# A change to a kernel

A Trainium2 kernel in raw Bass. Each change is traced through the code before it is run; then its result is given, and at the end why.

## The inputs

From the reference program:

~~~python
kernel_name = 'mk_prb_d1_jaxref_r8_6170c3'
~~~

The reference program's inputs, by name, type and shape:

~~~text
L0_attn_x: float32 [4, 1024, 128]
L0_attn_w_attn: float32 [128, 2056]
L0_attn_w_proj: float32 [1024, 128]
L0_attn_ln_w: float32 [64]
L0_ffn_ln_g: float32 [128]
L0_ffn_ln_b: float32 [128]
L0_ffn_Wr: float32 [128, 7]
L0_ffn_W1: float32 [7, 128, 512]
L0_ffn_W3: float32 [7, 128, 512]
L0_ffn_W2: float32 [7, 512, 128]
L0_ffn_W1s: float32 [128, 512]
L0_ffn_W3s: float32 [128, 512]
L0_ffn_W2s: float32 [512, 128]
~~~

## The kernel

This version passes the check below. Parts that the changes do not touch are left out, as marked.

~~~python
import math
from contextlib import ExitStack
import numpy as np
import concourse.bass as bass
from concourse import mybir
from concourse.alu_op_type import AluOpType as ALU
B, T, C = 4, 1024, 128
NB = 8
NBLK = B * NB
KVH = 8
HD = 64
NE = 7
# ... lines 13 to 20 left out
C_TOK, C_SEL, NCONST = 2640, 2672, 2736
PAIRS, NA, BATCH, HS = ((0, 1), (2, 3), (6, 7)), 8, 5, 130
# ... lines 23 to 25 left out
ORDER = (0, 2, 1, 3)
STEPS = ((1, 1), (1, 2), (0, 0), (1, 0), (2, 0), (2, 1), (3, 0), (3, 1), (3, 2), (3, 3))
DIAGONAL, LATER = [STEPS.index((w, 0)) for w in range(4)], [k for k, step in enumerate(STEPS) if step[1]]
SEARCHED = DIAGONAL[:1] + LATER
# ... lines 30 to 61 stand in the diff
def spread(rows):
    items = [(at + by * a + then * b, o, kind, a, b) for o, (kind, at, by, then, na, nb) in enumerate(rows)
             for a in range(na) for b in range(nb)]
    return [(kind, a, b) for _, _, kind, a, b in sorted(items)]
class Passed:
    def __init__(self, engine):
        self.engine, self.at = engine, {}
    def wait_ge(self, sem, value):
        if self.at.get(sem.name, 0) < value:
            self.engine.wait_ge(sem, value)
            self.at[sem.name] = value
def pair_of(s):
    p, k = divmod(s, 10)
# ... lines 75 to 77 left out
def valued(s):
    p, k = divmod(s, 10)
# ... lines 80 to 85 left out
def wanted(kind, i, p):
    if kind in ("k", "v", "swapk", "keys"):
        return p % 2 == 0 and p > 0
    if kind in ("wp", "ss", "scales", "roots", "spread", "tops", "rows"):
# ... lines 90 to 95 stand in the diff
        return p > 0
    if kind in ("decay", "select"):
        return p > 0 or i > 1
    return True
# ... lines 100 to 102 left out
    for kind, ticks in more:
        items += [(T0 + at, len(table), kind, c, 0) for c, at in enumerate(ticks)]
    return [(t, kind, p, i) for t, _, kind, p, i in sorted(items)]
def job_of(kind, p, i):
    if kind in ("k", "v", "swapk", "keys", "wp", "ss", "scales", "roots", "spread", "tops", "rows"):
        return kind, p // 2, i
    if kind in ("xe", "up", "down", "weights", "combine"):
        return kind, EXPERT_PAIRS.index(p), i
    return kind, p, i
PE_JOBS = [(t, job_of(kind, p, i)) for t, kind, p, i in agenda(PE_AT)]
FIRST = [(kind, 0, a) for kind, a, b in spread(PE_FIRST) if kind in ("q", "k", "v")]
FLIPS = ("xe", "ss")
# ... lines 115 to 118 left out
    bank, before, last = {}, {}, {}
# ... lines 120 to 123 left out
    for n, (job, banks) in enumerate(order):
# ... lines 125 to 129 left out
        before[job] = [(last.get(b), b) for b in banks]
# ... lines 131 to 134 left out
def block_program(nc, x, w_qkv, w_gate, wvT, w_proj, ln_w2, ln_g, ln_b, wr, w1, w3, w2, w1s, w3s, w2s, const,
# ... lines 136 to 139 left out
    v, s, te, g, sy = nc.vector, nc.scalar, nc.tensor, nc.gpsimd, nc.sync
# ... lines 141 to 144 left out
    H_d = nc.dram_tensor("H_d", (B * KVH * NB, 128), f32, kind="Internal").ap()
    ctx = ExitStack()
    with ctx:
# ... lines 148 to 151 left out
        def sems(names):
            return [sem(n) for n in names.split()]
# ... lines 154 to 157 left out
        K_ = sb("consts", NCONST)
        ident, utri, ustr, ones = (K_[:, o:o + 128] for o in (C_ID, C_UT, C_US, C_ONE))
        acc = sb("acc", NBLK * C)
        XT = sb("XT", NBLK * 128)
        W = sb("W", 2048)
        Wp = sb("Wp", 1024)
        GB = sb("GB", 2)
        WR = sb("WR", 16)
# ... lines 166 to 171 left out
        SM = sb("SM", 1024)
        SQ = [sb(f"SQ{i}", 1024) for i in range(2)]
        MR = sb("MR", 256)
# ... lines 175 to 181 stand in the diff
            def take(n):
                a = at[0]
                at[0] += n
                assert at[0] <= NU, at
                return U[:, a:a + n]
            return take
        take = carve(0)
        RAWq, SWPq, RAWk = (take(1024) for _ in range(3))
# ... lines 190 to 196 stand in the diff
        D = [take(384) for _ in range(3)]
        Y = [take(1024) for _ in range(4)]
# ... lines 199 to 205 stand in the diff
        XET, YE = take(384), take(384)
# ... lines 207 to 216 stand in the diff
        GT = [take(2048) for _ in range(2)]
        SIL = [take(512) for _ in range(2)]
        Z0 = GT[1][:, 0:7 * HS].rearrange("p (a c) -> p a c", c=HS)
# ... lines 220 to 230 stand in the diff
        s_g = [sem(f"s_g{i}") for i in range(2)]
        s_rb = [sem(f"s_rb{i}") for i in range(2)]
# ... lines 233 to 251 stand in the diff
            p, k, w, _, i, _ = pair_of(s)
            if i:
                return a_so, 6 * p + sum(n > 0 for _, n in STEPS[:k + 1])
            return (g_dw if w in HEAVY[p] else a_sd), weighed(p, w)
# ... lines 256 to 258 left out
        def read_out(job):
            kind, i = job[0], job[1]
            if kind == "score":
# ... lines 262 to 264 left out
                return (a_sh if w in HEAVY[p] else v_t), weighed(p, w)
            if kind == "q":
                return v_q, 2 * i + job[2] + 1
            if kind == "k":
                return v_k, 2 * i + job[2] + 1
            if kind == "v":
                return a_v, 2 * i + job[2] + 1
            if kind == "ss":
# ... lines 273 to 278 stand in the diff
                n = job[2]
                return (a_esilu, 4 * i + n + 1) if n < 4 else (v_eg, 4 * i + n - 3)
            return a_ye, i + 1
        x_v = x.rearrange("b (k p) c -> b p k c", p=128)
        out_v = out.rearrange("b (k p) c -> b p k c", p=128)
        acc_v = acc[:, :].rearrange("p (b k c) -> p b k c", b=B, k=NB)
        xe_z = xe_d.rearrange("(a p) c -> p a c", p=128)
        ye_z = ye_d.rearrange("(a p) c -> p a c", p=128)
        ye_v = ye_d.rearrange("(b k p) c -> b p k c", b=B, p=128)
# ... lines 288 to 294 stand in the diff
        PRUN = P[5][:, :].rearrange("p (a t) -> p a t", a=2)
        ZT_v = ZT.rearrange("p (b x n) -> p x n b", x=4, n=8)[:, 0]
        RT_v = RT.rearrange("p (b x n) -> p x n b", x=8, n=4)[:, 0]
# ... lines 298 to 307 left out
        def _(eng):
            sp = Passed(eng)
            sy.dma_start(acc_v[:, 0], x_v[0]).then_inc(s_x[0], 16)
            sy.dma_start(K_[:, 0:C_COS], const[:, 0:C_COS]).then_inc(s_c, 16)
            sy.dma_start(WR[:, 0:7], wr).then_inc(s_w, 16)
            sy.dma_start(WR[:, 8:16], w_gate).then_inc(s_w, 16)
            sy.dma_start(GB[:, 0:1], ln_g).then_inc(s_w, 16)
            sy.dma_start(GB[:, 1:2], ln_b).then_inc(s_w, 16)
            sy.dma_start(acc_v[:, 1], x_v[1]).then_inc(s_x[1], 16)
            sy.dma_start(W1S, w1s).then_inc(s_ws, 16)
            sy.dma_start(W3S, w3s).then_inc(s_ws, 16)
            sy.dma_start(W2S.rearrange("p (c n) -> p c n", c=4),
                         w2s.rearrange("(c p) n -> p c n", p=128)).then_inc(s_ws, 16)
            sy.dma_start(acc_v[:, 2], x_v[2]).then_inc(s_x[2], 16)
            sy.dma_start(acc_v[:, 3], x_v[3]).then_inc(s_x[3], 16)
            sy.dma_start(W4[:, :, 0:384], w_qkv).then_inc(s_wp, 16)
            sy.dma_start(wv_.rearrange("p (u n) -> p u n", u=4), wvT).then_inc(s_wp, 16)
# ... lines 325 to 386 left out
            def rows(u):
# ... lines 388 to 393 left out
            def store_roots(u):
                sp.wait_ge(v_rr, u + 1)
# ... lines 396 to 398 left out
                sy.dma_start(R_d[128 * (u % 2):128 * (u % 2) + 128], RR).then_inc(s_rd, 16)
            def spread_roots(u):
                sp.wait_ge(s_rd, 16 * (u + 1))
                sp.wait_ge(p_ss, u + 1)
                for i in range(2):
                    for hd in range(2):
                        sy.dma_start(SQ[i][64 * hd:64 * hd + 64, :].rearrange("p (m q) -> p m q", m=4),
                                     R_v[u % 2, 2 * i + hd].partition_broadcast(64)).then_inc(s_rb[i], 16)
            def place(kind, u, i):
                if kind == "swapq":
                    swap_q(u)
                elif kind == "swapk":
                    swap_k(u)
                elif kind == "keys":
                    copy_keys(u)
                elif kind == "row":
                    load_decay_row(u)
                elif kind == "tops":
                    store_tops(u)
                elif kind == "rows":
                    rows(u)
                elif kind == "roots":
                    store_roots(u)
                elif kind == "spread":
# ... lines 423 to 428 stand in the diff
                    sy.dma_start(YO[:, 1024 * u:1024 * u + 1024].rearrange("p (k c) -> p k c", c=128), ye_v[u]).then_inc(s_yo[u], 16)
# ... lines 430 to 435 stand in the diff
            for _, kind, p, i in agenda(SP_AT, [("load", LOAD_AT), ("store", STORE_AT)]):
                place(*(job_of(kind, p, i) if kind not in ("load", "store") else (kind, p, 0)))
            sp.wait_ge(s_z, 48)
            sp.wait_ge(s_hd, 32)
            sp.wait_ge(s_zy, 64)
            sp.wait_ge(s_ye, 48 * NE)
            sp.wait_ge(s_out, 16 * 8)
            sp.wait_ge(s_sc, 16 * 64)
            sp.wait_ge(s_k, 32 * 16)
            sp.wait_ge(s_rd, 16 * 16)
            sp.wait_ge(s_md, 16 * 16)
# ... lines 447 to 450 left out
        def _(eng):
            pe = Passed(eng)
            def bank_of(job):
                for last, b in BEFORE[job]:
# ... lines 455 to 462 stand in the diff
            def flip(to, src):
                return te.transpose(to, src, ident)
            def product(to, weights, moving, start=True, stop=True):
                for lo in (0, 64):
                    mm = te.matmul(to[lo:lo + 64], weights[:, lo:lo + 64], moving, start=start, stop=stop)
                return mm
            def setup(kind, a, b):
                if kind == "xt":
                    pe.wait_ge(s_c, 16)
                    pe.wait_ge(v_xc, a + 1)
                    pe.wait_ge(a_xt, 2 * a + b)
                    for q in range(4):
                        o = 512 * b + 128 * q
                        tr = te.transpose(P[6][:, 128 * q:128 * q + 128], XC[a % 2][:, o:o + 128], ident)
                    tr.then_inc(p_xt, 1)
                elif kind == "gate":
                    pe.wait_ge(s_w, 64)
                    pe.wait_ge(a_xt, 2 * a + b + 1)
                    for k in range(NB * a + 4 * b, NB * a + 4 * b + 4):
                        mm = te.matmul(P[5][:, 8 * k:8 * k + 8], XT[:, 128 * k:128 * k + 128], WR[:, 8:16],
                                       start=True, stop=True)
                    if b == 1:
                        mm.then_inc(p_gate, 1)
                elif kind == "ht":
# ... lines 487 to 491 left out
                    for q in range(4):
                        tr = te.transpose(P[7][:, 128 * q:128 * q + 128], hn_v[:, NB * a + 4 * b + q, 0:128], ident)
                    tr.then_inc(p_ht, 1)
                elif kind == "rt":
                    pe.wait_ge(a_ht, 2 * a + b + 1)
# ... lines 497 to 503 stand in the diff
                elif kind == "up":
                    i, par = 4 * a + b, b % 2
                    pe.wait_ge(a_ht, a + 1)
                    pe.wait_ge(s_ws, 48)
                    pe.wait_ge(a_silu, i - 1)
                    te.matmul(P[2 * par][:, :], W1S[:, 128 * b:128 * b + 128], hT[:, 512 * a:512 * a + 512],
                              start=True, stop=True).then_inc(p_ca, 1)
                    pe.wait_ge(v_gt, i - 1)
                    te.matmul(P[2 * par + 1][:, :], W3S[:, 128 * b:128 * b + 128], hT[:, 512 * a:512 * a + 512],
                              start=True, stop=True).then_inc(p_cb, 1)
                elif kind == "down":
                    pe.wait_ge(v_add, a)
                    for q in range(2 * b, 2 * b + 2):
                        for f in range(4):
                            pe.wait_ge(v_gt, 4 * a + f + 1)
                            mm = te.matmul(P[4][:, 128 * q:128 * q + 128],
                                           GT[a % 2][:, 512 * f + 128 * q:512 * f + 128 * q + 128],
                                           W2S[:, 128 * f:128 * f + 128], start=f == 0, stop=f == 3)
                    if b == 1:
                        mm.then_inc(p_sd, 1)
                elif kind == "wv":
                    pe.wait_ge(s_wp, 96)
                    for hh in range(2):
# ... lines 527 to 531 left out
                        for u in range(4):
                            mm = te.matmul(P[6 + hh][:, 64 * u:64 * u + 64], wv_[half, 128 * u:128 * u + 128],
                                           K_[half, C_H:C_H + 64], start=True, stop=True)
                        mm.then_inc(p_wv, 1)
                elif kind == "wpe":
# ... lines 537 to 540 left out
                    for hh in range(2):
                        mm = te.matmul(P[6 + a][64 * hh:64 * hh + 64, :], HLm[half, :], wp_v[half, hh],
# ... lines 543 to 563 left out
            def side(job):
                kind = job[0]
                if kind in ("q", "k"):
# ... lines 567 to 569 left out
                    pb = bank_of(job)
                    pe.wait_ge(s_wp, 96)
                    pe.wait_ge(a_xt, 2 * b + 2)
                    mm = product(pb[:, :], W[:, w:w + 128], XT[:, o:o + 512], start=True, stop=True)
                    mm.then_inc(p_q if kind == "q" else p_k, 1)
                elif kind == "v":
                    u, half = job[1:]
                    b, w = u // 4, 512 * (u % 4) + 384
                    pb = bank_of(job)
                    pe.wait_ge(a_xt, 2 * b + 2)
                    pe.wait_ge(a_wv, 2)
                    for q in range(4):
                        o = 1024 * b + 512 * half + 128 * q
                        mm = product(pb[:, 128 * q:128 * q + 128], XT[:, o:o + 128], W[:, w:w + 128], start=True, stop=True)
                    mm.then_inc(p_v, 1)
                elif kind == "ss":
                    u = job[1]
                    pb = bank_of(job)
                    pe.wait_ge(a_sq, 2 * u + 2)
                    pe.wait_ge(s_ct, 16)
                    for i in range(2):
                        for m in range(4):
                            mm = te.matmul(pb[32 * m:32 * m + 32, 0:256], K_[:, C_SEL + 32 * i:C_SEL + 32 * i + 32],
                                           SQ[i][:, 256 * m:256 * m + 256], start=i == 0, stop=i == 1)
                    mm.then_inc(p_ss, 1)
                elif kind == "wp":
                    u, half = job[1:]
                    h = 2 * u % 8
                    pb = bank_of(job)
                    pe.wait_ge(g_n, 2 * u + 2)
                    for q in range(4):
                        o = 512 * half + 128 * q
                        for pp in range(2):
# ... lines 603 to 608 stand in the diff
                    pe.wait_ge(s_xe, 16 * (e + 1))
                    for q in range(3):
                        tr = flip(pb[:, 128 * q:128 * q + 128], XE[e % 2][:, HS * q:HS * q + 128])
                    tr.then_inc(p_xe, 1)
                elif kind == "up":
                    e, n = job[1:]
                    w, f = n // 4, n % 4
                    pb = bank_of(job)
                    pe.wait_ge(a_xet, e + 1)
                    pe.wait_ge(s_ew, 48 * (e + 1))
                    product(pb[:, 0:384], EW[w][:, 128 * f:128 * f + 128], XET, start=True, stop=True).then_inc(p_up, 1)
                else:
                    e = job[1]
                    pb = bank_of(job)
                    for q in range(3):
                        for f in range(4):
                            pe.wait_ge(v_eg, 4 * e + f + 1)
                            mm = product(pb[:, 128 * q:128 * q + 128], GTe[:, 384 * f + 128 * q:384 * f + 128 * q + 128],
                                           EW[2][:, 128 * f:128 * f + 128], start=f == 0, stop=f == 3)
                    mm.then_inc(p_dn, 1)
            def scores(s):
                p, k, w, m, i, blocks = pair_of(s)
                u, ki = p // 2, p % 2
                pe.wait_ge(g_q, 2 * p + m // 2 + 1)
                pe.wait_ge(s_k, 32 * (u + 1))
                bank_of(("score", s))
                first = BANK["score", s]
                for n, j in enumerate(blocks):
                    for hd in range(2):
                        bank = P[first + hd]
                        rows = slice(64 * hd, 64 * hd + 64)
                        lo = 128 if i == 0 and n == 1 else 0
                        mm = te.matmul(bank[:, 256 * n:256 * n + 256 - lo],
                                       Kt[u % 2][(ki + hd) % 2][rows, 128 * j:128 * j + 128],
                                       Qt[p % 2][m // 2][rows, 256 * (m % 2) + lo:256 * (m % 2) + 256],
                                       start=True, stop=True)
                        if n == 1:
                            mm.then_inc(p_s, 1)
            def values(at):
                s = at - at % 10 + TAKEN[at % 10]
                p, k, w, m, i, blocks = pair_of(s)
                un, u, hu = 4 * p + w, p // 2, p % 2
                c = 256 * (w % 2)
                turns = taken_of(w, False)
# ... lines 653 to 659 stand in the diff
                    pe.wait_ge(a_v, 2 * u + m // 2 + 1)
                else:
                    pe.wait_ge(a_v, 2 * u + (2 * m - 1) // 4 + 1)
                pe.wait_ge(*squared(s))
                for n, j in enumerate(blocks):
                    for hd in range(2):
# ... lines 666 to 668 left out
                        mm = te.matmul(P[4][64 * hd:64 * hd + 64, c + lo:c + 256], vt, A[s % NA][:, o:o + 256 - lo],
                                       start=begins and n == 0, stop=ends and n == 1)
                mm.then_inc(p_av, 1)
            for kind, a, b in spread(PE_FIRST):
# ... lines 673 to 682 left out
        def _(eng):
            ac = Passed(eng)
            ac.wait_ge(s_w, 64)
            def setup(kind, a, b):
                o = 1024 * a + 512 * b
                if kind == "xt":
                    ac.wait_ge(p_xt, 2 * a + b + 1)
# ... lines 690 to 696 stand in the diff
                    ac.wait_ge(p_ca, i + 1)
                    ac.wait_ge(v_gt, i - 1)
                    s.activation(SIL[i % 2], P[2 * (i % 2)][:, :], ACT.Silu).then_inc(a_silu, 1)
# ... lines 700 to 707 left out
                elif kind == "wp":
# ... lines 709 to 713 left out
                elif kind == "es":
                    ac.wait_ge(v_esd, 1)
                    s.activation(ES[:, :], ES[:, :], ACT.Exp, scale=0.5).then_inc(a_es, 1)
# ... lines 717 to 721 left out
            def decays(p, w):
                un, m = 4 * p + w, ORDER[w]
                b, h = p // 8, p % 8
# ... lines 725 to 732 stand in the diff
                    ac.wait_ge(g_dw if wb in HEAVY[pb] else v_t, weighed(pb, wb))
                for k2 in range(2):
                    n = NB * KVH * b + KVH * (2 * m + k2) + h
                    lo, hi = (0, 256) if k2 == 0 else (256, 384)
                    ex = s.activation(D[un % 3][:, lo:hi], HR[:, 256 * m + 128 * k2:256 * m + 256], ACT.Exp,
                                      scale=1.0 if w in HEAVY[p] else 0.5,
                                      bias=(negH if w in HEAVY[p] else negG)[:, n:n + 1])
                ex.then_inc(a_d, 1)
            def side(job):
                kind = job[0]
                if kind == "q":
                    p, half = job[1:]
                    ac.wait_ge(p_q, 2 * p + half + 1)
                    ac.wait_ge(s_sq, 64 * p)
                    s.activation(RAWq[:, 512 * half:512 * half + 512], P[BANK[job]][:, :], ACT.Copy).then_inc(a_rq, 1)
                elif kind == "k":
                    u, half = job[1:]
                    ac.wait_ge(p_k, 2 * u + half + 1)
                    ac.wait_ge(s_sk, 64 * u)
                    s.activation(RAWk[:, 512 * half:512 * half + 512], P[BANK[job]][:, :], ACT.Copy).then_inc(a_rk, 1)
                elif kind == "v":
                    u, half = job[1:]
                    vt = Vt[u % 2].rearrange("p (k d) -> p k d", d=64)[:, 8 * half:8 * half + 8]
                    ac.wait_ge(p_v, 2 * u + half + 1)
                    ac.wait_ge(v_one, 2)
                    if u > 1:
# ... lines 759 to 764 stand in the diff
                    ac.wait_ge(p_up, 8 * e)
                    s.activation(XET, P[BANK[job]][:, 0:384], ACT.Identity, scale=GB[:, 0:1],
                                 bias=GB[:, 1:2]).then_inc(a_xet, 1)
                elif kind == "up" and job[2] < 4:
                    e, f = job[1:]
                    ac.wait_ge(p_up, 8 * e + f + 1)
                    ac.wait_ge(p_dn, e)
                    s.activation(GTe[:, 384 * f:384 * f + 384], P[BANK[job]][:, 0:384], ACT.Silu).then_inc(a_esilu, 1)
                elif kind == "down":
                    e = job[1]
                    ac.wait_ge(p_dn, e + 1)
                    ac.wait_ge(s_ye, 48 * e)
                    for q in range(3):
                        gate = XE[e % 2][:, HS * q + 129:HS * q + 130]
                        ye = s.activation(YE[:, 128 * q:128 * q + 128], P[BANK[job]][:, 128 * q:128 * q + 128], ACT.Copy,
                                          scale=gate)
                    ye.then_inc(a_ye, 1)
            def free(s):
                if s >= NA:
                    ac.wait_ge(v_mx, searched(s - NA))
                    ac.wait_ge(p_av, valued(s - NA))
            def square(n):
# ... lines 787 to 789 left out
                if i == 0:
                    a_ = A[n % NA].rearrange("p (a t) -> p a t", a=2)[:, :, 0:384]
                    if w in HEAVY[p]:
                        free(n)
                        first = 512 * BANK["score", n]
# ... lines 795 to 800 left out
                else:
# ... lines 802 to 804 left out
                    for t, j in enumerate(blocks):
                        c = ES_AT[m] + 16 * m * (p // 8) + KVH * j + p % 8
                        sq = s.activation(A[n % NA].rearrange("p (a n t) -> p n a t", a=2, n=2)[:, t],
# ... lines 808 to 837 left out
        def _(eng):
# ... lines 839 to 1106 left out
            def setup(kind, a, b):
# ... lines 1108 to 1113 left out
                elif kind == "gate":
                    i = 4 * a + b
                    ve.wait_ge(a_silu, i + 1)
                    ve.wait_ge(p_cb, i + 1)
                    if a == 1:
                        ve.wait_ge(s_z, 48)
                    ve.wait_ge(p_sd, a - 1)
                    v.tensor_tensor(GT[a % 2][:, 512 * b:512 * b + 512], SIL[i % 2], P[2 * (i % 2) + 1][:, :],
                                    ALU.mult).then_inc(v_gt, 1)
                elif kind == "add":
                    o = 512 * a
                    ve.wait_ge(p_sd, a + 1)
                    v.tensor_tensor(acc[:, o:o + 512], P[4][:, :], acc[:, o:o + 512], ALU.add).then_inc(v_add, 1)
                elif kind == "hl":
                    ve.wait_ge(s_wp, 96)
                    ve.wait_ge(s_c, 16)
# ... lines 1130 to 1136 left out
                    side((kind, 0, a))
            def side(job):
                kind = job[0]
                if kind == "wp":
# ... lines 1141 to 1150 stand in the diff
                    ve.wait_ge(p_up, 8 * e + f + 5)
                    ve.wait_ge(a_esilu, 4 * e + f + 1)
                    v.tensor_tensor(gt, gt, P[BANK[job]][:, 0:384], ALU.mult).then_inc(v_eg, 1)
                elif kind == "q":
                    p, half = job[1:]
                    ve.wait_ge(a_rq, 2 * p + half + 1)
                    ve.wait_ge(s_ct, 16)
                    if p > 1:
                        ve.wait_ge(p_s, 20 * (p - 2) + (20 if half else 12))
                    v.tensor_tensor(Qt[p % 2][half][:, :], P[BANK[job]][:, :], cosT[:, 512 * half:512 * half + 512],
                                    ALU.mult).then_inc(v_q, 1)
                else:
                    u, half = job[1:]
                    cols = slice(512 * half, 512 * half + 512)
                    ve.wait_ge(a_rk, 2 * u + half + 1)
                    ve.wait_ge(s_ct, 16)
                    if u > 1:
                        ve.wait_ge(p_s, 40 * (u - 1))
                    v.tensor_tensor(Kt[u % 2][0][:, cols], P[BANK[job]][:, :], cosT[:, cols], ALU.mult).then_inc(v_k, 1)
            def diagonal(s):
# ... lines 1171 to 1175 left out
                if s >= NA:
                    ve.wait_ge(p_av, valued(s - NA))
                    ve.wait_ge(v_mx, searched(s - NA))
                first = 512 * BANK["score", s]
                ve.wait_ge(p_s, 2 * s + 2)
                v.scalar_tensor_tensor(A[s % NA].rearrange("p (a t) -> p a t", a=2)[:, :, 0:384],
                                       PS[:, first:first + 1024].rearrange("p (a t) -> p a t", a=2)[:, :, 0:384],
                                       8.0 * GUARD, bc(D[un % 3], 1, 2), ALU.add, ALU.mult).then_inc(v_t, 1)
            def maximum(s):
# ... lines 1185 to 1193 left out
                if i == m:
                    ve.wait_ge(v_red, un)
                if m == 0:
                    a4 = A[s % NA].rearrange("p (a n t) -> p a n t", a=2, n=4)
                    v.tensor_tensor(RUN.rearrange("p (a n t) -> p a n t", a=2, n=2), a4[:, :, 0:2], a4[:, :, 0:3:2],
                                    ALU.max).then_inc(v_mx, 1)
                    fold(un)
# ... lines 1201 to 1207 stand in the diff
                    v.tensor_tensor(PRUN[:, :, 128:256], PRUN[:, :, 128:256], diag[:, :, 1, 0:128], ALU.max).then_inc(v_mx, 1)
                    done += 2
                for n in range(1 if i == 1 else 0, 2):
                    ve.wait_ge(v_mx, done)
                    v.tensor_tensor(run if i == m and n == 1 else PRUN, a_[:, :, n], PRUN, ALU.max).then_inc(v_mx, 1)
# ... lines 1213 to 1215 left out
            def fold(un):
                p, w = divmod(un, 4)
                u, c = p // 2, 16 * (un % 16)
                if u > 1:
                    ve.wait_ge(s_md, 16 * (u - 1))
                ve.wait_ge(v_mx, 16 * p + MAXOPS[w + 1])
                v.tensor_reduce(MR[:, c:c + 16], RUN.rearrange("p (b r) -> p b r", r=32), AX, ALU.max,
                                apply_transpose=True).then_inc(v_red, 1)
            def scales(u, part):
                at = 14 * u + 1
                if part == 0:
                    ve.wait_ge(s_g[u % 2], 64 * (u // 2 + 1))
                    v.tensor_reduce(M_.rearrange("p (a c) -> p a c", a=2),
                                    MF[:, 128 * (u % 2):128 * (u % 2) + 128].rearrange("p (a j c) -> p a c j", a=2, j=4), AX,
                                    ALU.max).then_inc(v_m, 1)
                    if u == 0:
                        v.memset(RT, 0.0).then_inc(v_f, 1)
                    ve.wait_ge(p_ss, u + 1)
                    v.transpose(ZT, P[BANK["ss", u, 0]][:, 0:256]).then_inc(v_tz, 1)
                    ve.wait_ge(v_tz, u + 1)
                    v.tensor_scalar(ys_v.bitcast(i32), ZT_v.bitcast(i32), -0.5, 1597463007.0, ALU.mult, ALU.add).then_inc(v_f, 1)
                    ve.wait_ge(v_f, at + 1)
                    v.tensor_tensor(ts, ys, ys, ALU.mult).then_inc(v_f, 1)
                    ve.wait_ge(v_f, at + 2)
                    v.scalar_tensor_tensor(ts_v, ts_v, -0.5, ZT_v, ALU.mult, ALU.mult).then_inc(v_f, 1)
                    ve.wait_ge(v_f, at + 3)
                    v.scalar_tensor_tensor(ys, ts, 1.5, ys, ALU.add, ALU.mult).then_inc(v_f, 1)
                elif part == 1:
                    ve.wait_ge(v_f, at + 4)
                    v.tensor_tensor(dens_v, ys_v[:, 4:8], ZT_v[:, 4:8], ALU.mult).then_inc(v_f, 1)
                    ve.wait_ge(v_f, at + 5)
                    ve.wait_ge(v_m, u + 1)
                    v.scalar_tensor_tensor(dens, M_, 0.5e-6, dens, ALU.mult, ALU.add).then_inc(v_f, 1)
                    ve.wait_ge(v_f, at + 6)
                    v.scalar_tensor_tensor(dens, dens, 2e-15, M_, ALU.mult, ALU.mult).then_inc(v_f, 1)
                    ve.wait_ge(v_f, at + 7)
                    v.tensor_tensor(zs_v, dens_v, ZT_v[:, 0:4], ALU.add).then_inc(v_f, 1)
                else:
                    y, y_v, t, t_v = ys[:, 0:32], ys_v[:, 0:4], ts[:, 0:32], ts_v[:, 0:4]
                    for n in range(2):
                        ve.wait_ge(v_f, at + 8 + 3 * n)
                        v.tensor_tensor(t, y, y, ALU.mult).then_inc(v_f, 1)
                        ve.wait_ge(v_f, at + 9 + 3 * n)
                        v.scalar_tensor_tensor(t, t, -0.5, zs, ALU.mult, ALU.mult).then_inc(v_f, 1)
                        ve.wait_ge(v_f, at + 10 + 3 * n)
                        if n == 0:
                            v.scalar_tensor_tensor(y, t, 1.5, y, ALU.add, ALU.mult).then_inc(v_f, 1)
                        else:
                            v.scalar_tensor_tensor(RT_v, t_v, 1.5, y_v, ALU.add, ALU.mult).then_inc(v_f, 1)
                    ve.wait_ge(v_f, at + 14)
                    ve.wait_ge(s_rd, 16 * u)
# ... lines 1267 to 1273 stand in the diff
                if kind == "scale":
                    diagonal(10 * p + DIAGONAL[i])
                elif kind == "top":
                    maximum(10 * p + SEARCHED[i])
                elif kind == "scales":
                    scales(p // 2, i)
                elif kind == "gates":
                    ve.wait_ge(v_gk, 1)
                    ve.wait_ge(s_sc, 16 * 32)
                    v.tensor_copy(hn_v[:, :, 129], gk[:, :]).then_inc(v_gk, 1)
                elif kind == "add":
# ... lines 1285 to 1296 stand in the diff
            def normalise(b):
                _, (_, _, _, _, rs2) = norm_small(b)
                po.wait_ge(v_xc, b + 1)
# ... lines 1300 to 1304 left out
            def rotate(job):
# ... lines 1306 to 1308 left out
                po.wait_ge(s_ct, 16)
                if kind == "q":
                    to, sw, made, added, cosine = Qt[u % 2][half][:, :], SWPq[:, cols], g_mq, g_q, v_q
                    po.wait_ge(s_sq, 64 * (u + 1))
                else:
                    to, sw, made, added, cosine = Kt[u % 2][0][:, cols], SWPk[:, cols], g_mk, g_k, v_k
                    po.wait_ge(s_sk, 64 * (u + 1))
# ... lines 1316 to 1318 left out
                g.tensor_tensor(to, to, sw, ALU.add).then_inc(added, 1)
            def weigh(p, w):
                n = 10 * p + DIAGONAL[w]
                a_ = A[n % NA].rearrange("p (a t) -> p a t", a=2)[:, :, 0:384]
                po.wait_ge(a_sh, weighed(p, w))
# ... lines 1324 to 1434 left out
~~~

## The check

Each version is built for the chip and then run in the instruction-level simulator with its race detector on. The run must end, and the outputs must be finite and agree with the reference within bounds. A version can fail by a data race, a semaphore race, a deadlock, NaN or inf, wrong values, a read of memory that it has not written, or a refusal by the build. The simulator fills memory that was never written with NaN and refuses most reads of bytes that still belong to an earlier tile.

## Change 1, to the kernel above

~~~diff
--- before.py
+++ after.py
@@ -30,32 +30,34 @@
 TAKEN = (2, 0, 1, 3, 4, 5, 7, 8, 9, 6)
 ES_AT = (0, 0, 64, 192)
 MAXOPS = (0, 1, 6, 9, 16)
+NTAIL = 2
+NSH = 8 - NTAIL
 HEAVY = [(3,)] * 9 + [(1, 3)] * 23
 EXPERT_PAIRS, EARLY = (11, 14, 17, 20, 23, 26, 29), 6
 PE_FIRST = [("xt", 22, 28.59, 4.36, 4, 2), ("gate", 31.08, 28, 0.97, 4, 2), ("ht", 32.16, 28.14, 5.08, 4, 2),
-            ("rt", 41.4, 27.8, 1.12, 4, 2), ("up", 33.04, 24.16, 6.2, 8, 4), ("down", 66.9, 24.8, 6.12, 8, 2),
+            ("rt", 41.4, 27.8, 1.12, 4, 2), ("up", 33.04, 24.16, 6.2, NSH, 4), ("down", 66.9, 24.8, 6.12, NSH, 2),
             ("wv", 134.1, 0, 0, 1, 1), ("wpe", 138.72, 1, 0, 2, 1), ("cs", 132.53, 0, 0, 1, 1),
             ("hc", 144.93, 0, 0, 1, 1), ("tt", 155.59, 0, 0, 1, 1), ("cn", 162.68, 0, 0, 1, 1),
             ("k", 147.14, 4.08, 0, 2, 1), ("q", 167.45, 4, 0, 2, 1), ("v", 159.28, 4.43, 0, 2, 1)]
-ACT_FIRST = [("xt", 22.31, 28.84, 4.68, 4, 2), ("ht", 37.33, 28.36, 3.36, 4, 2), ("silu", 39.95, 23.79, 6.11, 8, 4),
+ACT_FIRST = [("xt", 22.31, 28.84, 4.68, 4, 2), ("ht", 37.33, 28.36, 3.36, 4, 2), ("silu", 39.95, 23.79, 6.11, NSH, 4),
              ("wv", 130.05, 0, 0, 1, 1), ("wp", 143.43, 1.04, 0, 2, 1), ("ex", 117.57, 0, 0, 1, 1),
              ("hs", 149.37, 0, 0, 1, 1), ("es", 169, 0, 0, 1, 1), ("e1", 172.32, 0, 0, 1, 1),
              ("k", 151.74, 4.33, 0, 2, 1), ("q", 190.18, 4, 0, 2, 1), ("v", 163.14, 3.92, 0, 2, 1)]
-DVE_FIRST = [("norm", 4.77, 29.15, 0.82, 4, 30), ("gate", 39.97, 24.16, 6.28, 8, 4), ("add", 83.46, 24.04, 0, 8, 1),
+DVE_FIRST = [("norm", 4.77, 29.15, 0.82, 4, 30), ("gate", 39.97, 24.16, 6.28, NSH, 4), ("add", 83.46, 24.04, 0, NSH, 1),
              ("hl", 110.14, 0, 0, 1, 1), ("one", 132.74, 0, 0, 1, 1), ("forget", 117.51, 0.77, 0, 36, 1), ("forget", 173.9, 0.5, 0, 2, 1),
              ("logits", 128.9, 0, 0, 1, 1), ("route", 149.17, 0.64, 0, 52, 1), ("k", 153.48, 3.98, 0, 2, 1),
              ("q", 187.97, 4.31, 0, 2, 1)]
 POOL_FIRST = [("norm", 38.88, 32.76, 0, 3, 1), ("scatter", 170.28, 4.09, 0, EARLY, 1),
               ("select", 294.1, 6.18, 0, 2, 1), ("k", 159.29, 8.22, 0, 2, 1),
               ("q", 232.63, 8.35, 0, 2, 1)]
-PE_AT = [(37.72, 'ss', 0), (67.72, 'wp', 0), (68.61, 'wp', 1), (2.88, 'xe', 0), (10.38, 'up', 0), (10.98, 'up', 1), (19.08, 'up', 2), (32.45, 'up', 3), (33.97, 'up', 4), (38.85, 'up', 5), (45.84, 'up', 6), (45.85, 'up', 7), (53.18, 'down', 0), (-25.42, 'k', 0), (-20.62, 'k', 1), (-19.97, 'q', 0), (-16.69, 'q', 1), (-13.67, 'v', 0), (5.29, 'v', 1)]
-ACT_AT = [(15.27, 'nt', 0), (27.7, 'nt', 1), (-1.8, 'decay', 0), (-0.92, 'decay', 1), (0.43, 'decay', 2), (10.28, 'decay', 3), (35.85, 'sq', 0), (28.66, 'sq', 1), (10.61, 'xe', 0), (21.13, 'up', 0), (23.78, 'up', 1), (25.45, 'up', 2), (45.43, 'up', 3), (62.53, 'down', 0), (-21.92, 'k', 0), (-20.49, 'k', 1), (-10.98, 'q', 0), (-10.23, 'q', 1), (-7.23, 'v', 0), (9.88, 'v', 1), (6.96, 'square', 0), (7.5, 'square', 1), (14.68, 'square', 2), (15.16, 'square', 3), (15.26, 'square', 4), (15.77, 'square', 5), (7.99, 'weigh', 0), (8.07, 'weigh', 1), (13.69, 'weigh', 2), (14.95, 'weigh', 3)]
-DVE_AT = [(29.51, 'scales', 0), (31.4, 'scales', 1), (36.84, 'scales', 2), (63.26, 'wp', 0), (63.3, 'wp', 1), (30.1, 'up', 4), (30.39, 'up', 5), (43.42, 'up', 6), (43.45, 'up', 7), (-27.66, 'k', 0), (-27.53, 'k', 1), (-16.89, 'q', 0), (-16.71, 'q', 1), (-7.07, 'scale', 0), (-5.98, 'scale', 1), (0.98, 'scale', 2), (2.91, 'scale', 3), (2.27, 'top', 0), (4.08, 'top', 1), (4.93, 'top', 2), (5.56, 'top', 3), (7.87, 'top', 4), (12.43, 'top', 5), (12.68, 'top', 6)]
+PE_AT = [(20.50, "sup", 0), (20.60, "sup", 1), (20.70, "sup", 2), (20.80, "sup", 3), (20.90, "sup", 4), (21.00, "sup", 5), (21.10, "sup", 6), (21.20, "sup", 7), (30.30, "sup", 8), (30.40, "sup", 9), (30.50, "sup", 10), (30.60, "sup", 11), (30.70, "sup", 12), (30.80, "sup", 13), (30.90, "sup", 14), (31.00, "sup", 15), (29.0, "sdn", 0), (40.0, "sdn", 1), (37.72, 'ss', 0), (67.72, 'wp', 0), (68.61, 'wp', 1), (2.88, 'xe', 0), (10.38, 'up', 0), (10.98, 'up', 1), (19.08, 'up', 2), (32.45, 'up', 3), (33.97, 'up', 4), (38.85, 'up', 5), (45.84, 'up', 6), (45.85, 'up', 7), (53.18, 'down', 0), (-25.42, 'k', 0), (-20.62, 'k', 1), (-19.97, 'q', 0), (-16.69, 'q', 1), (-13.67, 'v', 0), (5.29, 'v', 1)]
+ACT_AT = [(24.70, "sup", 0), (24.80, "sup", 1), (24.90, "sup", 2), (25.00, "sup", 3), (34.10, "sup", 4), (34.20, "sup", 5), (34.30, "sup", 6), (34.40, "sup", 7), (15.27, 'nt', 0), (27.7, 'nt', 1), (-1.8, 'decay', 0), (-0.92, 'decay', 1), (0.43, 'decay', 2), (10.28, 'decay', 3), (35.85, 'sq', 0), (28.66, 'sq', 1), (10.61, 'xe', 0), (21.13, 'up', 0), (23.78, 'up', 1), (25.45, 'up', 2), (45.43, 'up', 3), (62.53, 'down', 0), (-21.92, 'k', 0), (-20.49, 'k', 1), (-10.98, 'q', 0), (-10.23, 'q', 1), (-7.23, 'v', 0), (9.88, 'v', 1), (6.96, 'square', 0), (7.5, 'square', 1), (14.68, 'square', 2), (15.16, 'square', 3), (15.26, 'square', 4), (15.77, 'square', 5), (7.99, 'weigh', 0), (8.07, 'weigh', 1), (13.69, 'weigh', 2), (14.95, 'weigh', 3)]
+DVE_AT = [(21.00, "sup", 0), (21.10, "sup", 1), (21.20, "sup", 2), (21.30, "sup", 3), (34.40, "sup", 4), (34.50, "sup", 5), (34.60, "sup", 6), (34.70, "sup", 7), (33.9, "sdn", 0), (41.0, "sdn", 1), (29.51, 'scales', 0), (31.4, 'scales', 1), (36.84, 'scales', 2), (63.26, 'wp', 0), (63.3, 'wp', 1), (30.1, 'up', 4), (30.39, 'up', 5), (43.42, 'up', 6), (43.45, 'up', 7), (-27.66, 'k', 0), (-27.53, 'k', 1), (-16.89, 'q', 0), (-16.71, 'q', 1), (-7.07, 'scale', 0), (-5.98, 'scale', 1), (0.98, 'scale', 2), (2.91, 'scale', 3), (2.27, 'top', 0), (4.08, 'top', 1), (4.93, 'top', 2), (5.56, 'top', 3), (7.87, 'top', 4), (12.43, 'top', 5), (12.68, 'top', 6)]
 POOL_AT = [(53.03, 'combine', 0), (76.29, 'combine', 1), (84.1, 'combine', 2), (-9.73, 'select', 0), (-9.23, 'select', 1), (-9.12, 'select', 2), (5.57, 'select', 3), (0.72, 'heavy', 0), (4.98, 'heavy', 1), (5.64, 'heavy', 2), (9.49, 'heavy', 3), (69.16, 'norm', 0), (55.0, 'norm', 1), (-21.65, 'k', 0), (-13.19, 'k', 1), (-12.54, 'q', 0), (-10.24, 'q', 1)]
 SCATTER_AT = [18 * c / 5 for c in range(64 - EARLY)]
 GATES_AT = [SCATTER_AT[32 - EARLY] - 1]
 SP_FIRST = [("row", 0), ("swapk", 0), ("swapq", 0), ("keys", 0)]
-SP_AT = [(26.0, 'tops', 0), (33.34, 'rows', 0), (-26.51, 'swapk', 0), (-25.12, 'swapq', 0), (-21.73, 'keys', 0), (-21.74, 'row', 0), (-10.42, 'weights', 0), (-6.32, 'weights', 1), (34.86, 'roots', 0), (36.65, 'spread', 0)]
+SP_AT = [(2.0, "sload", 0), (26.0, 'tops', 0), (33.34, 'rows', 0), (-26.51, 'swapk', 0), (-25.12, 'swapq', 0), (-21.73, 'keys', 0), (-21.74, 'row', 0), (-10.42, 'weights', 0), (-6.32, 'weights', 1), (34.86, 'roots', 0), (36.65, 'spread', 0)]
 LOAD_AT = [20 * EXPERT_PAIRS[-1] + 76 + b for b in range(B)]
 ADD_AT = [LOAD_AT[c // 2] + 14 + c % 2 for c in range(2 * B)]
 STORE_AT = [max(ADD_AT[2 * b + 1], 20 * (8 * b + 7) + 64) + 6 for b in range(B)]
@@ -90,6 +92,8 @@
         return p % 2 == 1
     if kind in ("sq", "norm"):
         return p % 2 == i
+    if kind in ("sload", "sup", "sdn"):
+        return p == 31
     if kind in ("xe", "up", "down", "weights", "combine"):
         return p in EXPERT_PAIRS
     if kind in ("q", "swapq", "row"):
@@ -175,7 +179,7 @@
         Kt = [[sb(f"Kt{u}{i}", 1024) for i in range(2)] for u in range(2)]
         Qt = [[sb(f"Qt{i}{half}", 512) for half in range(2)] for i in range(2)]
         AX_ = sb("AX", 1024 * (NA - 6))
-        NU = 25920
+        NU = 26176
         U = sb("U", NU)
         def carve(first):
             at = [first]
@@ -190,7 +194,7 @@
         take = carve(3072)
         MORE = [take(1024) for _ in range(2)] + [AX_[:, 1024 * i:1024 * i + 1024] for i in range(NA - 6)]
         SWPk = take(1024)
-        take = carve(6912)
+        take = carve(7168)
         Vt = [take(1024) for _ in range(2)]
         A = [take(1024) for _ in range(4)] + MORE
         RUN = take(512)
@@ -199,7 +203,7 @@
         ZT, RT, RR, MF = (take(256) for _ in range(4))
         take = carve(20224)
         HR = take(1024)
-        EXPERTS = 21248
+        EXPERTS = 21504
         take = carve(EXPERTS)
         EW = [take(512) for _ in range(3)]
         XE = [take(3 * HS) for _ in range(2)]
@@ -207,10 +211,14 @@
         GTe = take(1536)
         YO = U[:, EXPERTS:EXPERTS + 4096]
         HL = sb("HL", 1)
+        HX = [U[:, 6144 + 512 * i:6656 + 512 * i] for i in range(NTAIL)]
+        TW = [U[:, 512 * i:512 * i + 512] for i in range(3)]
+        TG = [[RAWk[:, 0:512], RAWk[:, 512:1024], SWPk[:, 0:512], SWPk[:, 512:1024]],
+              [Kt[0][i][:, 512 * j:512 * j + 512] for i in range(2) for j in range(2)]]
         take = carve(3072)
         RW_ = take(2048)
         wpr = take(1024)
-        take = carve(6912)
+        take = carve(7168)
         XC = [take(1024) for _ in range(2)]
         hT = take(4096)
         W1S, W3S, W2S = take(512), take(512), take(512)
@@ -220,11 +228,13 @@
         take = carve(EXPERTS)
         hn = take(NBLK * HS)
         wv_ = take(512)
+        def hidden(half):
+            return HX[half - NSH] if half >= NSH else hT[:, 512 * half:512 * half + 512]
         hn_v = hn.rearrange("p (k c) -> p k c", c=HS)
         PS = ctx.enter_context(nc.psum_tensor("PS", [128, 4096], f32))
         P = [PS[:, 512 * i:512 * i + 512] for i in range(8)]
-        s_c, s_ct, s_w, s_hd, s_z, s_zy, s_sc, s_ye, s_out, s_wp, s_ws, s_ew, s_xe, s_hr, s_rd, s_md = sems(
-            "s_c s_ct s_w s_hd s_z s_zy s_sc s_ye s_out s_wp s_ws s_ew s_xe s_hr s_rd s_md")
+        s_c, s_ct, s_w, s_hd, s_z, s_zy, s_sc, s_ye, s_out, s_wp, s_ws, s_ew, s_xe, s_hr, s_rd, s_md, s_tw = sems(
+            "s_c s_ct s_w s_hd s_z s_zy s_sc s_ye s_out s_wp s_ws s_ew s_xe s_hr s_rd s_md s_tw")
         s_x = [sem(f"s_x{i}") for i in range(4)]
         s_k = sem("s_k")
         s_sq, s_sk = sem("s_sq"), sem("s_sk")
@@ -233,19 +243,19 @@
         s_yo = [sem(f"s_yo{i}") for i in range(B)]
         p_xt, p_gate, p_ht, p_rt, p_ca, p_cb, p_sd, p_wv, p_wpe, p_cs, p_hc, p_tt, p_cn = sems(
             "p_xt p_gate p_ht p_rt p_ca p_cb p_sd p_wv p_wpe p_cs p_hc p_tt p_cn")
-        p_s, p_av, p_q, p_k, p_v, p_ss, p_wp, p_xe, p_up, p_dn = sems(
-            "p_s p_av p_q p_k p_v p_ss p_wp p_xe p_up p_dn")
+        p_s, p_av, p_q, p_k, p_v, p_ss, p_wp, p_xe, p_up, p_dn, p_su, p_sn = sems(
+            "p_s p_av p_q p_k p_v p_ss p_wp p_xe p_up p_dn p_su p_sn")
         a_xt, a_ht, a_silu, a_wv, a_wp, a_ex, a_hs, a_es, a_e1 = sems(
             "a_xt a_ht a_silu a_wv a_wp a_ex a_hs a_es a_e1")
-        a_so, a_sd, a_sh, a_rq, a_rk, a_v, a_d, a_nt, a_sq, a_xet, a_esilu, a_ye = sems(
-            "a_so a_sd a_sh a_rq a_rk a_v a_d a_nt a_sq a_xet a_esilu a_ye")
+        a_so, a_sd, a_sh, a_rq, a_rk, a_v, a_d, a_nt, a_sq, a_xet, a_esilu, a_ye, a_su = sems(
+            "a_so a_sd a_sh a_rq a_rk a_v a_d a_nt a_sq a_xet a_esilu a_ye a_su")
         v_z, v_st, v_ag, v_rs, v_xc, v_hn, v_gt, v_add, v_hl, v_one = sems(
             "v_z v_st v_ag v_rs v_xc v_hn v_gt v_add v_hl v_one")
         v_ch, v_lg, v_na, v_z1, v_pre, v_lG, v_hc, v_ng, v_esd, v_es = sems(
             "v_ch v_lg v_na v_z1 v_pre v_lG v_hc v_ng v_esd v_es")
         v_ro, v_oh, v_tot, v_cnt, v_is, v_e1, v_gk = sems("v_ro v_oh v_tot v_cnt v_is v_e1 v_gk")
-        v_t, v_mx, v_red, v_q, v_k, v_m, v_tz, v_f, v_rr, v_wp, v_cmb, v_eg = sems(
-            "v_t v_mx v_red v_q v_k v_m v_tz v_f v_rr v_wp v_cmb v_eg")
+        v_t, v_mx, v_red, v_q, v_k, v_m, v_tz, v_f, v_rr, v_wp, v_cmb, v_eg, v_su = sems(
+            "v_t v_mx v_red v_q v_k v_m v_tz v_f v_rr v_wp v_cmb v_eg v_su")
         g_hn, g_mq, g_q, g_mk, g_k, g_sel, g_n, g_dw = sems("g_hn g_mq g_q g_mk g_k g_sel g_n g_dw")
         BANK, BEFORE = bank_plan()
         def squared(s):
@@ -273,6 +283,11 @@
                 return v_tz, i + 1
             if kind == "wp":
                 return v_wp, 2 * i + job[2] + 1
+            if kind == "sup":
+                n = job[2]
+                return (a_su, n // 2 + 1) if n % 2 == 0 else (v_su, n // 2 + 1)
+            if kind == "sdn":
+                return v_add, NSH + job[2] + 1
             if kind == "xe":
                 return a_xet, i + 1
             if kind == "up":
@@ -288,7 +303,7 @@
         xe_v = xe_d.rearrange("(e a p) c -> e p a c", e=NE, p=128)
         RW = RW_.rearrange("p (a n) -> p a n", a=4)
         W4 = W[:, :].rearrange("p (u n) -> p u n", u=4)
-        CHOICE = U[:, 19712:20224]
+        CHOICE = U[:, 19968:20480]
         HLm = SM[:, 448:512]
         Hs, Hc = RW[:, 3, 0:256], RW[:, 2, 0:256]
         cosT, sinT = K_[:, C_COS:C_COS + 1024], K_[:, C_SIN:C_SIN + 1024]
@@ -423,6 +438,13 @@
                     spread_roots(u)
                 elif kind == "weights":
                     load_expert(u, i == 0)
+                elif kind == "sload":
+                    sp.wait_ge(s_sq, 64 * 32)
+                    sp.wait_ge(g_q, 64)
+                    sy.dma_start(TW[0], w1s).then_inc(s_tw, 16)
+                    sy.dma_start(TW[1], w3s).then_inc(s_tw, 16)
+                    sy.dma_start(TW[2].rearrange("p (c n) -> p c n", c=4),
+                                 w2s.rearrange("(c p) n -> p c n", p=128)).then_inc(s_tw, 16)
                 elif kind == "load":
                     sp.wait_ge(s_ye, 48 * NE)
                     sp.wait_ge(p_dn, NE)
@@ -430,6 +452,8 @@
                 else:
                     sp.wait_ge(v_wp, 8 * u + 8)
                     sp.wait_ge(v_cmb, 2 * u + 2)
+                    if u == B - 1:
+                        sp.wait_ge(v_add, 8)
                     store_out(u)
             for kind, i in SP_FIRST:
                 place(kind, 0, i)
@@ -455,8 +479,8 @@
                     if last is not None:
                         pe.wait_ge(*read_out(last))
                     elif b < 4:
-                        pe.wait_ge(a_silu, 32)
-                        pe.wait_ge(v_gt, 32)
+                        pe.wait_ge(a_silu, 4 * NSH)
+                        pe.wait_ge(v_gt, 4 * NSH)
                     else:
                         pe.wait_ge(a_wp, b - 5)
                 return P[BANK[job]]
@@ -497,7 +521,7 @@
                     if a == B - 1:
                         pe.wait_ge(v_ch, 1)
                     for k in range(NB * a + 4 * b, NB * a + 4 * b + 4):
-                        mm = te.matmul(P[5][:, 256 + 8 * k:256 + 8 * k + 7], hT[:, 128 * k:128 * k + 128],
+                        mm = te.matmul(P[5][:, 256 + 8 * k:256 + 8 * k + 7], hidden(k // 4)[:, 128 * (k % 4):128 * (k % 4) + 128],
                                        WR[:, 0:7], start=True, stop=True)
                     if b == 1:
                         mm.then_inc(p_rt, 1)
@@ -603,6 +627,21 @@
                             mm = product(pb[:, 128 * q:128 * q + 128], Y[(2 * u + pp) % 4][:, o:o + 128],
                                            Wp[:, 128 * (h + pp):128 * (h + pp) + 128], start=pp == 0, stop=pp == 1)
                     mm.then_inc(p_wp, 1)
+                elif kind == "sup":
+                    c, n = divmod(job[2], 8)
+                    f, w = divmod(n, 2)
+                    pb = bank_of(job)
+                    pe.wait_ge(s_tw, 48)
+                    te.matmul(pb[:, :], TW[w][:, 128 * f:128 * f + 128], HX[c], start=True, stop=True).then_inc(p_su, 1)
+                elif kind == "sdn":
+                    c = job[2]
+                    pb = bank_of(job)
+                    for q in range(4):
+                        for f in range(4):
+                            pe.wait_ge(v_su, 4 * c + f + 1)
+                            mm = te.matmul(pb[:, 128 * q:128 * q + 128], TG[c][f][:, 128 * q:128 * q + 128],
+                                           TW[2][:, 128 * f:128 * f + 128], start=f == 0, stop=f == 3)
+                    mm.then_inc(p_sn, 1)
                 elif kind == "xe":
                     e = job[1]
                     pb = bank_of(job)
@@ -653,7 +692,7 @@
                 begins, ends = at % 10 == turns[0], at % 10 == turns[-1]
                 if at % 10 in (0, 4):
                     if at == 0:
-                        pe.wait_ge(v_add, 8)
+                        pe.wait_ge(v_add, NSH)
                     else:
                         pe.wait_ge(a_nt, 2 * p + w // 2)
                 if i == 0:
@@ -690,7 +729,7 @@
                     s.activation(XT[:, o:o + 512], P[6][:, :], ACT.Copy).then_inc(a_xt, 1)
                 elif kind == "ht":
                     ac.wait_ge(p_ht, 2 * a + b + 1)
-                    s.activation(hT[:, o:o + 512], P[7][:, :], ACT.Identity, scale=GB[:, 0:1],
+                    s.activation(hidden(2 * a + b), P[7][:, :], ACT.Identity, scale=GB[:, 0:1],
                                  bias=GB[:, 1:2]).then_inc(a_ht, 1)
                 elif kind == "silu":
                     i = 4 * a + b
@@ -725,8 +764,8 @@
                 ac.wait_ge(s_hr, 16 * (p + 1))
                 ac.wait_ge(v_ng, 2)
                 if un < 3:
-                    ac.wait_ge(p_sd, 8)
-                    ac.wait_ge(p_cb, 32)
+                    ac.wait_ge(p_sd, NSH)
+                    ac.wait_ge(p_cb, 4 * NSH)
                     ac.wait_ge(p_rt, 4)
                 else:
                     pb, wb = divmod(un - 3, 4)
@@ -759,6 +798,13 @@
                         ac.wait_ge(p_av, 20 * (u - 1))
                     s.activation(vt[:, :, 0:63], P[BANK[job]][:, :].rearrange("p (k d) -> p k d", d=64)[:, :, 0:63],
                                  ACT.Copy).then_inc(a_v, 1)
+                elif kind == "sup":
+                    c, f = divmod(job[2], 4)
+                    ac.wait_ge(p_su, 8 * c + 2 * f + 1)
+                    ac.wait_ge(g_k, 32)
+                    ac.wait_ge(s_sk, 64 * 16)
+                    ac.wait_ge(p_s, 600)
+                    s.activation(TG[c][f], P[BANK["sup", 31, 8 * c + 2 * f]][:, :], ACT.Silu).then_inc(a_su, 1)
                 elif kind == "xe":
                     e = job[1]
                     ac.wait_ge(p_xe, e + 1)
@@ -1141,10 +1187,23 @@
                     u, half = job[1:]
                     o = 1024 * (u // 4) + 512 * half
                     ve.wait_ge(p_wp, 2 * u + half + 1)
-                    ve.wait_ge(v_add, 8)
+                    ve.wait_ge(v_add, NSH + downs)
                     ve.wait_ge(v_wp, 2 * u + half)
                     ve.wait_ge(v_cmb, added)
                     v.tensor_tensor(acc[:, o:o + 512], P[BANK[job]][:, :], acc[:, o:o + 512], ALU.add).then_inc(v_wp, 1)
+                elif kind == "sup":
+                    c, f = divmod(job[2], 4)
+                    ve.wait_ge(p_su, 8 * c + 2 * f + 2)
+                    ve.wait_ge(a_su, 4 * c + f + 1)
+                    v.tensor_tensor(TG[c][f], TG[c][f], P[BANK["sup", 31, 8 * c + 2 * f + 1]][:, :], ALU.mult).then_inc(v_su, 1)
+                elif kind == "sdn":
+                    c = job[2]
+                    o = 512 * (NSH + c)
+                    ve.wait_ge(p_sn, c + 1)
+                    ve.wait_ge(v_add, NSH + c)
+                    ve.wait_ge(v_wp, projected)
+                    ve.wait_ge(v_cmb, added)
+                    v.tensor_tensor(acc[:, o:o + 512], P[BANK[job]][:, :], acc[:, o:o + 512], ALU.add).then_inc(v_add, 1)
                 elif kind == "up" and job[2] >= 4:
                     e, f = job[1], job[2] - 4
                     gt = GTe[:, 384 * f:384 * f + 384]
@@ -1201,7 +1260,7 @@
                     return
                 done = 16 * p + MAXOPS[w] + (0 if i == 1 else 2 * i - 1)
                 if i == 1:
-                    ve.wait_ge(v_add, 8)
+                    ve.wait_ge(v_add, NSH)
                     ve.wait_ge(v_mx, done)
                     v.tensor_tensor(PRUN, a_[:, :, 0], diag[:, :, 0], ALU.max).then_inc(v_mx, 1)
                     ve.wait_ge(v_mx, done + 1)
@@ -1267,7 +1326,7 @@
                     v.transpose(RR, RT).then_inc(v_rr, 1)
             norming = [norms(b) for b in range(B)]
             forgetting, routing = forget(), route()
-            added = projected = 0
+            added = projected = downs = 0
             for kind, a, b in spread(DVE_FIRST):
                 setup(kind, a, b)
             for t, kind, p, i in agenda(DVE_AT, [("gates", GATES_AT), ("add", ADD_AT)]):
@@ -1285,12 +1344,14 @@
                     a_ = acc[:, 512 * p:512 * p + 512]
                     ve.wait_ge(s_yo[p // 2], 16)
                     ve.wait_ge(v_cmb, p)
+                    ve.wait_ge(v_add, NSH + downs)
                     ve.wait_ge(v_wp, projected)
                     v.tensor_tensor(a_, a_, YO[:, 512 * p:512 * p + 512], ALU.add).then_inc(v_cmb, 1)
                     added += 1
                 else:
                     side(job_of(kind, p, i))
                     projected += kind == "wp"
+                    downs += kind == "sdn"
         @block.gpsimd
         def _(eng):
             po = Passed(eng)
~~~

### Trace

1. Diff hunks, in order.
   - `NTAIL = 2`, `NSH = 8 - NTAIL` = 6. The setup lists for up, down, silu, gate and add shrink from 8 to 6 halves.
   - New agenda kinds: `sup` (16 on PE, 8 on ACT, 8 on DVE), `sdn` (2 on PE, 2 on DVE) and `sload` on SP, wanted only at p = 31.
   - `NU` 25920→26176. The two `carve(6912)` become `carve(7168)`, `EXPERTS` 21248→21504, `CHOICE` 19712:20224→19968:20480. `take = carve(20224)` for `HR` is unchanged.
   - New views `HX`, `TW`, `TG`, and `hidden(half)`.
   - New semaphores s_tw, p_su, p_sn, a_su, v_su, and new `read_out` entries.
   - The constants 8 and 32 become NSH and 4*NSH in `bank_of`, `values`, `decays`, `maximum` and `wp`. Store 3 also waits `v_add, 8`.
   - New bodies for sload, sup and sdn. `downs` counts in the DVE loop.

2. Column layout of U, attention side. From 7168: Vt 2048 → 9216, A 4096 → 13312, RUN 512 → 13824, D 1152 → 14976, Y 4096 → 19072, ZT/RT/RR/MF 1024 → 20096. `HR` is 20224..21248. EXPERTS starts at 21504. No two of these meet.

3. Column layout, setup side. XC 2048 → 9216, hT 4096 → 13312, W1S/W3S/W2S 1536 → 14848, GT 4096 → 18944, SIL 1024 → 19968. CHOICE follows at 19968..20480. hn is 21504 + 4160 = 25664, and wv_ ends at 26176 = NU, so the space fits.
   - Does CHOICE meet anything? `HR` begins at 20224, so CHOICE columns 256..511 are HR columns 0..255.
   - Before, CHOICE ended at exactly 20224, and EXPERTS began where HR ended. The printed setup carves put nothing else there. The sharing is new.

4. Are those two users ordered? `decays` reads `HR[:, 256 * m + 128 * k2:256 * m + 256]`, so m = 0 reads columns 0..255. The row DMA has to fill them, under s_hr.
   - `SP_FIRST = [("row", 0), ("swapk", 0), ...]` puts row 0 on that queue ahead of the swap that feeds the first rotation. ACT's first k copy has tick 151.74, and Pool's first k has 159.29.
   - DVE route covers 149.17 + 0.64*51 = 181.8, and PE's routing jobs tt and cn have ticks 155.59 and 162.68. So the row load is placed inside routing, when a buffer named CHOICE would be live.
   - The bodies of `load_decay_row` and `route` are left out, so the exact CHOICE accesses are unseen. The diff adds no wait to the row load. Any ordering would have to be an old wait that the old disjoint layout did not need for these columns.
   - The Trainium skill's DMA page says ordering must come from completion semaphores. Program placement on separate queues supplies none. This stands as a probable race between the HR write and CHOICE accesses.

5. HX at 6144..7168. Setup RW_ is 3072..5120 and wpr ends at 6144; SWPk also ends at 6144, and Vt starts at 7168. ACT writes `hidden(6)` and `hidden(7)` at a = 3. PE's rt waits `a_ht, 2 * a + b + 1` = 8 before any sup. Readers and writers of HX agree.

6. TW at 0..1536 covers RAWq and half of SWPq. `sp.wait_ge(s_sq, 64 * 32)` retires the swap reads, and `g_q, 64` retires Pool's last rotation (32 pairs of 2 halves). Matmul waits s_tw 48, three whole DMAs. That closes TW.

7. TG[0] reuses RAWk and SWPk. `s_sk, 64 * 16` and `g_k, 32` finish the 16 key pairs. TG[1] is Kt[0], whose last even u is 14, p = 28 and 29. `p_s, 600` = 20*30 covers all their scores. The DVE product waits `a_su, 4 * c + f + 1`. No hole here.

8. Setup waits. The last add is half 5, so P[4]'s first values wait at NSH = 6 is exact. `a_silu, 4 * NSH` = 24 is the full count, and D waits p_sd 6 and p_cb 24. At the tail, sdn takes v_add from 6 to 7 and 8, and store 3 waits 8. Adds to acc are chained through v_wp, v_cmb and downs. These counts are consistent.

9. Tick order at p = 31. By tick, PE has sup 0..7 (20.5 to 21.2), wp of u = 14 (67.72 − 40 = 27.72, then 28.61), sdn 0 (29.0), sup 8..15 (30.3 to 31.0), then ss of u = 15 (37.72).
   - DVE runs sup 0..3 (21.0), wp (23.26), scales 0 (29.51), scales 1 (31.4), sdn 0 (33.9), sup 4..7 (34.4).
   - Scales 0 has `ve.wait_ge(p_ss, u + 1)` = 16, incremented by ss, whose tick comes after that of sup 15.
   - Can PE reach ss? PAIRS gives six banks: 0, 1, 2, 3, 6, 7. sdn 0 and sup 8..15 are nine jobs, so at least three reuse a bank within that group.
   - Release of sdn 0 is `v_add, NSH + job[2] + 1` = 7, and of sup 9 is v_su 5. Both come from DVE instructions queued behind scales 0. Only even sups are released by ACT.

10. First trips under least-recent rotation, if PE takes its jobs in tick order: sup 0..5 fill six banks; sup 6 and 7 take those of sup 0 and 1; wp takes two, sdn 0 one, and sup 8..12 the next five. Sup 13 then gets sdn 0's bank and waits v_add 7. DVE waits p_ss 16 and PE waits v_add 7, so neither moves. The selection lines of `bank_plan` are left out. A plan that reused only the banks of even sups would escape, so this hang is likely but not proven.

11. Operand legality. te.matmul writes PSUM, at 512 fp32 columns for sup. The DVE product has one PSUM input. TG and TW are SBUF, and DMA touches only SBUF and DRAM. Each sdn q group completes f = 0..3 before the next, so a later start clears no unfinished sum.

12. Weighing. Two faults are open: the unmoved HR beneath the moved CHOICE, met during setup at the first row load, and the PE–DVE cycle at p = 31, met near the end. Both lean on left-out lines. The overlap itself is arithmetic, and it would be met hundreds of microseconds earlier. The forecast is a data race on U columns 20224..20480, with the late hang as second choice.

Verdict before the run: it fails with a data race (chance of passing: 12 in 100).

### Result

The version failed with a data race.

~~~text
RaceCondition: Single-core race (core 0)
WRITE(U) without proper synchronization with prior op WRITE(U) which is DVE instruction #288, but this WRITE is only synchronized with DVE instructions through #272. The current op is SDMA packets on HWDGE queue of SP (qSPDynamicHW) engines 0,1,2,3,4,5,6,7,8,9,10,11,12,13,14,15 (#28 on engine 0).
Prior Instruction I-8768 : DVE Memset wait:S[v_lg]>=1 out=[dt.float32@U_set+19968:[[26176, 128], [1, 512]]] mode=Const constant=0  update:S[v_ch]++1
Current Instruction I-84 :  SP DMACopy wait:S[s_hd]>=32 out=[dt.float32@U_set+20224:[[26176, 128], [1, 1024]]] in=[dt.float32@H_d_set:[[0, 128], [1, 1024]]] queue=qSPDynamicHW mode=Copy oob_is_err=True cce_op=AluOpType.bypass single_packet=False ant_dge_precooked=True  update:S[s_hr]+=16
~~~

## Trying a fix

Step 4 found it: the DVE memset of `CHOICE`, base 19968 and 512 wide, shares columns 20224 to 20479 with the SP write of `HR`, base 20224 and 1024 wide. That load waits only for `s_hd` at 32. `HR` must move 256 columns, as its neighbours did.

~~~diff
--- before.py
+++ after.py
@@ -202,5 +202,5 @@
         Y = [take(1024) for _ in range(4)]
         ZT, RT, RR, MF = (take(256) for _ in range(4))
-        take = carve(20224)
+        take = carve(20480)
         HR = take(1024)
         EXPERTS = 21504
~~~

`HR` becomes 20480 to 21504, starting where `CHOICE` ends and stopping where `EXPERTS` starts, so the reported write meets no routing buffer and `NU` still holds. The patch adds no wait. It leaves the hang of steps 9 and 10: at p = 31 `scales` waits for `p_ss` at 16 ahead of `sdn` 0, while PE likely needs that `sdn` bank released before it issues `ss`. That hidden fault weighs heavily. Chance of passing: 14 in 100.

The patched version passed the check.

The run confirms that moving `HR` removes the reported race and that the patched version ends; the patched version was not run on a chip. It cures the fault, adds no wait and gives up no part of the change. The forecast's "It leaves the hang of steps 9 and 10" is false: the run ended without that hang. It was a guess about PE's job order: the left-out `jobs_of` puts ss ahead of sup 8..15. The printed carves show no other place to mend.

## Why change 1 failed

Work on different queues is ordered only by semaphores, a rule of the Trainium skill's page "Trainium Architecture — The Big Picture". Before the change, disjoint columns protected these two writes. A chip could be harmed too (not run): a late memset would zero decay inputs, or the copy would overwrite `CHOICE` after its clearing.

The trace in hindsight. Steps 3 and 4 decided it: "CHOICE columns 256..511 are HR columns 0..255" recounts correctly against both printed offsets.

Step 4 tied the clash to routing ("when a buffer named CHOICE would be live"), a guess at left-out bodies. The reported partner is the memset, which waits `v_lg` and increments `v_ch`.

Step 10's "Sup 13 then gets sdn 0's bank and waits v_add 7" rested on step 9's tick order, but the left-out `jobs_of` puts ss ahead of sup 8..15. The patched version keeps every sup and sdn line and ran to its end, so that hang does not occur under the actual plan.

Step 12's "hundreds of microseconds earlier" has no measured time behind it.

To carry over. When buffers carved at absolute offsets are shifted, recompute both ends of every view, including carves the diff leaves alone; where two now overlap, find the wait that orders their users, since the former disjointness may have been the only protection.
